# A change to a kernel

A Trainium2 kernel in Tile for eight cores. Each change is traced through the code before it is run; then its result is given, and at the end why.

## The inputs

From the reference program:

~~~python
kernel_name = 'mk_seq_preln_d1_jaxref_r4_07a966'
~~~

The reference program's inputs, by name, type and shape, before any split over the cores:

~~~text
L0_attn_x: bfloat16 [4, 512, 512]
L0_attn_Wq: bfloat16 [512, 512]
L0_attn_bq: bfloat16 [512]
L0_attn_Bq: bfloat16 [16, 512]
L0_attn_Aq: bfloat16 [512, 16]
L0_attn_Wk: bfloat16 [512, 512]
L0_attn_bk: bfloat16 [512]
L0_attn_Bk: bfloat16 [16, 512]
L0_attn_Ak: bfloat16 [512, 16]
L0_attn_Wv: bfloat16 [512, 512]
L0_attn_bv: bfloat16 [512]
L0_attn_Bv: bfloat16 [16, 512]
L0_attn_Av: bfloat16 [512, 16]
L0_attn_Wo: bfloat16 [512, 512]
L0_attn_bo: bfloat16 [512]
L0_attn_Bo: bfloat16 [16, 512]
L0_attn_Ao: bfloat16 [512, 16]
L0_ffn_w_gate: bfloat16 [512, 2048]
L0_ffn_w_up: bfloat16 [512, 2048]
L0_ffn_w_down: bfloat16 [2048, 512]
~~~

## The kernel

This version passes the check below.

~~~python
from concourse import mybir
import concourse.bass as bass
from concourse.libnrt import PhysicalAddress, get_dma_mask_from_physical
from concourse.replica_groups import logical_to_physical_core_id
from concourse.masks import make_identity
BF = mybir.dt.bfloat16
F32 = mybir.dt.float32
ALU = mybir.AluOpType
ACTF = mybir.ActivationFunctionType
AX = mybir.AxisListType
Pool = mybir.EngineType.Pool
def input_shard_spec():
    s = {"L0_attn_x": (("core_a", "core_b"), None, None)}
    for n in "qkv":
        s["L0_attn_W" + n] = ("hbm", None)
        s["L0_attn_A" + n] = ("hbm", None)
        s["L0_attn_b" + n] = ("hbm",)
    return s
def _peer(arm, r):
    base = arm.logical - arm.logical % 8
    phys = logical_to_physical_core_id(base + r, arm.node_id_4)
    pa = PhysicalAddress.from_phys(phys, node_id=arm.node_id_4)
    return pa, get_dma_mask_from_physical(arm.pa.phys, phys)
def kernel(tc, ins, outs):
    nc = tc.nc
    out = outs[0]
    g = lambda n: ins["L0_attn_" + n]
    PE, DVE, ACT, GP, SP = nc.tensor, nc.vector, nc.scalar, nc.gpsimd, nc.sync
    SCALE = 32 ** -0.5
    U32 = mybir.dt.uint32
    U16 = mybir.dt.uint16
    with tc.sbuf_pool(name="c", bufs=1) as cp, tc.sbuf_pool(name="w", bufs=2) as wp, tc.psum_pool(name="ps", bufs=1) as pp:
        T = lambda shape, name, dt=BF: cp.tile(shape, dt, name=name)
        psA = lambda shape, name, dt=F32: pp.tile(shape, dt, name=name, tag="A", bufs=2)
        psS = lambda shape, name, dt=F32: pp.tile(shape, dt, name=name, tag="S", bufs=3)
        psV = lambda shape, name, dt=F32: pp.tile(shape, dt, name=name, tag="V", bufs=1)
        wn = T([128, 3, 2, 512], "wn")
        xnat = T([128, 4, 512], "xnat")
        bnat = T([96, 512], "bnat")
        bon = T([16, 512], "bon")
        boT = T([128, 4, 16], "boT")
        anat = T([128, 3, 2, 16], "anat")
        bcol = T([128, 3, 2, 1], "bcol")
        won = T([128, 4, 512], "won")
        aon = T([128, 4, 16], "aon")
        aoT = T([33, 512], "aoT")
        rcv = T([128, 2, 256], "rcv")
        every = T([128, 8, 2, 512], "every")
        ident = T([128, 128], "ident")
        ones = T([128, 512], "ones")
        neg1 = T([128, 128], "neg1")
        ax = T([128, 3, 2, 128], "ax")
        stt = T([128, 4, 32], "stt")
        toT = T([33, 256], "toT")
        mcs = [T([128, 128], "mc%d" % i) for i in range(3)]
        zero = lambda eng, ap: eng.memset(ap.bitcast(U32), 0)
        DVE.memset(ones[:], 1.0)
        zero(DVE, bnat[:])
        make_identity(nc, ident[:])
        GP.memset(neg1[:], -1.0)
        half = T([128, 4, 2], "half", F32)
        GP.memset(half[:, :, 0:1], -0.5)
        GP.memset(half[:, :, 1:2], 0.5)
        epst = T([128, 1], "epst", F32)
        GP.memset(epst[:], 1e-5)
        zero(GP, ax[:])
        zero(GP, stt[:])
        for m in mcs:
            zero(GP, m[:])
        zero(GP, rcv[:])
        zero(GP, every[:])
        zero(GP, aoT[0:32, :])
        zero(GP, toT[0:32, :])
        GP.memset(toT[32:33, :], 1.0)
        pid = SP.partition_id()
        h = pid % 2
        ACT.dma_start(out=wn[:, 0], in_=g("Wq")[:, :].rearrange("(t p) d -> p t d", p=128))
        xr = g("x")[0]
        SP.dma_start(out=xnat[:, 0:2], in_=xr[bass.ds((1 - h) * 256, 256), :].rearrange("(t p) d -> p t d", p=128))
        SP.dma_start(out=xnat[:, 2:4], in_=xr[bass.ds(h * 256, 256), :].rearrange("(t p) d -> p t d", p=128))
        for i, n in enumerate("qkv"):
            SP.dma_start(out=bnat[(0, 16, 64)[i]:(0, 16, 64)[i] + 16, :], in_=g("B" + n)[:, :])
        SP.dma_start(out=wn[:, 1], in_=g("Wk")[:, :].rearrange("(t p) d -> p t d", p=128))
        for i, n in enumerate("qkv"):
            SP.dma_start(out=anat[:, i], in_=g("A" + n)[:, :].rearrange("(t p) r -> p t r", p=128))
        SP.dma_start(out=wn[:, 2], in_=g("Wv")[:, :].rearrange("(t p) d -> p t d", p=128))
        for i, n in enumerate("qkv"):
            SP.dma_start(out=bcol[:, i], in_=g("b" + n)[:].rearrange("(t p o) -> p t o", p=128, o=1))
        SP.dma_start(out=bon[:, 0:256], in_=g("Bo")[:, bass.ds(h * 256, 256)])
        SP.dma_start(out=bon[:, 256:512], in_=g("Bo")[:, bass.ds((1 - h) * 256, 256)])
        wov = g("Wo")
        SP.dma_start(out=won[:, :, 0:256], in_=wov[:, bass.ds(h * 256, 256)].rearrange("(t p) d -> p t d", p=128))
        SP.dma_start(out=won[:, :, 256:512], in_=wov[:, bass.ds((1 - h) * 256, 256)].rearrange("(t p) d -> p t d", p=128))
        SP.dma_start(out=aon[:], in_=g("Ao")[:, :].rearrange("(t p) r -> p t r", p=128))
        SP.dma_start(out=aoT[32:33, :], in_=g("bo")[:].rearrange("(o d) -> o d", o=1))
        wg = T([128, 4, 2048], "wg")
        wu = T([128, 4, 2048], "wu")
        wd = T([128, 4, 4, 512], "wd")
        wgv = ins["L0_ffn_w_gate"][:, :].rearrange("(t p) i -> p t i", p=128)
        wuv = ins["L0_ffn_w_up"][:, :].rearrange("(t p) i -> p t i", p=128)
        wdv = ins["L0_ffn_w_down"][:, :].rearrange("(b p a) d -> p b a d", p=128, a=4)
        for c in range(2):
            SP.dma_start(out=wg[:, :, c * 1024:(c + 1) * 1024], in_=wgv[:, :, c * 1024:(c + 1) * 1024])
            SP.dma_start(out=wu[:, :, c * 1024:(c + 1) * 1024], in_=wuv[:, :, c * 1024:(c + 1) * 1024])
            SP.dma_start(out=wd[:, 2 * c:2 * c + 2], in_=wdv[:, 2 * c:2 * c + 2])
        ACT.preload_act_table_set("natural_log_exp_and_others")
        with tc.collective(replica_groups=[list(range(8))], shared_outs=[every[:], rcv[:]], sems=3) as cc, tc.manual_schedule(engines={mybir.EngineType.PE, mybir.EngineType.Activation, mybir.EngineType.DVE}):
            p = psV([128, 512], "warm")
            for i in range(6):
                PE.matmul(p[:], ones[:, 0:128], ones[:], start=True, stop=True)
            wT = T([128, 4, 768], "wT")
            def wtr(i, eng):
                p = psS([128, 4, 256], "wtp", BF)
                for ot in range(2):
                    for dt in range(4):
                        PE.transpose(p[:, dt, ot * 128:ot * 128 + 128], wn[:, i, ot, dt * 128:dt * 128 + 128], ident[:])
                eng(wT[:, :, i * 256:(i + 1) * 256], p[:])
            xT = T([128, 4, 512], "xT")
            st6 = T([128, 4, 6], "st6", F32)
            mv = T([128, 4, 2], "mv", F32)
            wtr(0, ACT.copy)
            def xtr(c):
                xp = psA([128, 4, 256], "xtp", BF)
                for t in (2 * c, 2 * c + 1):
                    for dt in range(4):
                        PE.transpose(xp[:, dt, (t % 2) * 128:(t % 2) * 128 + 128], xnat[:, t, dt * 128:dt * 128 + 128], ident[:])
                    DVE.bn_stats(st6[:, t], xnat[:, t])
                for t in (2 * c, 2 * c + 1):
                    DVE.bn_aggr(mv[:, t], st6[:, t])
                ACT.copy(xT[:, :, c * 256:c * 256 + 256], xp[:])
            xtr(0)
            bT = T([128, 4, 96], "bT")
            p = psV([128, 4, 96], "btp", BF)
            for dt in range(4):
                PE.transpose(p[:, dt], bnat[:, dt * 128:dt * 128 + 128], ident[0:96, 0:96])
            ACT.copy(bT[:], p[:])
            xtr(1)
            wtr(1, DVE.tensor_copy)
            rs = T([128, 4, 2], "rs", F32)
            lnv = T([128, 4, 1], "lnv", F32)
            rhl = T([128, 4, 2], "rhl")
            ACT.activation(lnv[:], mv[:, :, 1:2], ACTF.Ln, bias=epst[:])
            rstd, std = rs[:, :, 0:1], rs[:, :, 1:2]
            ACT.activation(rstd, lnv[:], ACTF.Exp, scale=-0.5)
            ACT.activation(std, lnv[:], ACTF.Exp, scale=0.5)
            wtr(2, ACT.copy)
            DVE.tensor_copy(stt[:, :, 0:2], mv[:, :, 0:1].to_broadcast([128, 4, 2]))
            DVE.tensor_tensor(stt[:, :, 2:4], mv[:, :, 0:1].to_broadcast([128, 4, 2]), stt[:, :, 0:2], ALU.subtract)
            DVE.tensor_copy(rhl[:, :, 0:1], rstd)
            DVE.tensor_tensor(rhl[:, :, 1:2], rstd, rhl[:, :, 0:1], ALU.subtract)
            DVE.tensor_copy(stt[:, :, 4:5], std)
            DVE.tensor_tensor(stt[:, :, 5:6], std, stt[:, :, 4:5], ALU.subtract)
            lt = T([128, 512], "lt")
            lp = psA([128, 512], "ltp")
            qT = T([128, 2, 512], "qT")
            kT = T([128, 2, 512], "kT")
            v = T([128, 4, 256], "v")
            axT = T([128, 768], "axT")
            pj = {}
            def pmain(hg, i, ps):
                p = pj[hg, i] = ps([128, 512], "qkp")
                c0 = i * 256 + hg * 128
                def mm(dt):
                    PE.matmul(p[:], wT[:, dt, c0:c0 + 128], xT[:, dt], start=(dt == 0), stop=False)
                return [lambda dt=dt: mm(dt) for dt in range(4)]
            def pfin(hg, i):
                p = pj[hg, i]
                c0 = i * 256 + hg * 128
                PE.matmul(p[:], axT[:, c0:c0 + 128], lt[:], start=False, stop=True)
                DVE.tensor_tensor((qT, kT)[i][:, hg], p[:], rbc[:], ALU.mult)
            def vproj(t):
                p = psV([128, 256], "vp")
                for dt in range(4):
                    PE.matmul(p[:], xT[:, dt, t * 128:t * 128 + 128], wT[:, dt, 512:768], start=(dt == 0), stop=False)
                PE.matmul(p[:], lt[:, t * 128:t * 128 + 128], axT[:, 512:768], start=False, stop=True)
                ACT.activation(v[:, t], p[:], ACTF.Copy, scale=rs[:, t, 0:1])
            bw = psV([128, 112], "bw")
            def wsums(p, c, i):
                for ot in range(2):
                    for dt in range(4):
                        c0 = i * 256 + ot * 128
                        PE.matmul(p[:, c + ot:c + ot + 1], wT[:, dt, c0:c0 + 128], ones[:, 0:1], start=(dt == 0), stop=(dt == 3))
            wsums(bw, 96, 0)
            for dt in range(4):
                PE.matmul(bw[:, 0:96], ones[:, 0:128], bT[:, dt], start=(dt == 0), stop=(dt == 3))
            for dt in range(2):
                PE.matmul(lp[0:96, :], bT[:, dt], xT[:, dt], start=(dt == 0), stop=False)
            wsums(bw, 98, 1)
            for dt in range(2, 4):
                PE.matmul(lp[0:96, :], bT[:, dt], xT[:, dt], start=False, stop=(dt == 3))
            wsums(bw, 100, 2)
            for t in range(4):
                PE.matmul(lp[96:128, t * 128:t * 128 + 128], stt[:, t], ident[:], start=True, stop=True, tile_position=(0, 96))
            ACT.copy(lt[:], lp[:])
            p = psS([128, 512], "rbp")
            for t in range(4):
                for e in range(2):
                    PE.matmul(p[:, t * 128:t * 128 + 128], rhl[:, t, e:e + 1].to_broadcast([128, 128]), ident[:], start=(e == 0), stop=(e == 1))
            rbc = T([128, 512], "rbc", F32)
            ACT.copy(rbc[:], p[:])
            for f in pmain(0, 0, psS):
                f()
            ab = T([128, 3, 2, 16], "ab", F32)
            abs_ = T([128, 3, 2], "abs_", F32)
            wsn = T([128, 3, 2, 1], "wsn", F32)
            DVE.tensor_tensor(ab[:, 0:2], anat[:, 0:2], bw[:, 0:32].rearrange("p (w o r) -> p w o r", w=2, o=1).to_broadcast([128, 2, 2, 16]), ALU.mult)
            DVE.tensor_tensor(ab[:, 2:3], anat[:, 2:3], bw[:, 64:80].rearrange("p (w o r) -> p w o r", w=1, o=1).to_broadcast([128, 1, 2, 16]), ALU.mult)
            DVE.tensor_reduce(abs_[:], ab[:], AX.X, ALU.add)
            for w, r in ((0, 0), (1, 16), (0, 32), (1, 48), (2, 64)):
                GP.tensor_scalar(ax[:, w, :, r:r + 16], anat[:, w], 0.5, 0.0, ALU.mult, ALU.add)
            GP.tensor_copy(ax[:, :, :, 100:102], bcol[:].to_broadcast([128, 3, 2, 2]))
            def axstep(n, w0, w1, wsp):
                w = slice(w0, w1)
                if n == 0:
                    DVE.scalar_tensor_tensor(wsn[:, w, :, 0], abs_[:, w], -0.5, wsp.rearrange("p (w o) -> p w o", o=2), ALU.mult, ALU.subtract)
                elif n == 1:
                    DVE.tensor_copy(ax[:, w, :, 96:97], wsn[:, w])
                elif n == 2:
                    DVE.tensor_tensor(ax[:, w, :, 97:98], wsn[:, w], ax[:, w, :, 96:97], ALU.subtract)
                elif n == 3:
                    DVE.tensor_copy(ax[:, w, :, 98:100], ax[:, w, :, 96:98])
                else:
                    p = psV([128, (w1 - w0) * 256], "axp", BF)
                    for i in range(w0, w1):
                        for ot in range(2):
                            c0 = (i - w0) * 256 + ot * 128
                            PE.transpose(p[:, c0:c0 + 128], ax[:, i, ot], ident[:])
                    ACT.copy(axT[:, w0 * 256:w1 * 256], p[:])
            for n in range(5):
                axstep(n, 0, 3, bw[:, 96:102])
            DVE.tensor_tensor(lt[32:64, :], lp[0:32, :], lt[0:32, :], ALU.subtract)
            for f in pmain(0, 1, psS):
                f()
            pfin(0, 0)
            pfin(0, 1)
            snd = T([128, 2, 256], "snd")
            own = T([128, 2, 256], "own")
            UN = [(0, 0), (1, 0), (0, 1), (1, 1), (2, 0), (2, 1), (3, 0), (3, 1)]
            st = {}
            def S(u, j):
                qt, hg = UN[u]
                s = psS([128, 512], "s")
                r = slice(32 * j, 32 * j + 32)
                PE.matmul(s[:], qT[r, hg, qt * 128:qt * 128 + 128], kT[r, hg, :], start=True, stop=True)
                DVE.tensor_reduce(mcs[u % 3][:, 32 * j:32 * j + 1], s[:], AX.X, ALU.max)
            def mx(u, nf):
                mf = psS([128, 512], "mf")
                for i in range(nf):
                    PE.matmul(mf[:, 128:512], ones[:, 0:128], ones[:, 0:384], start=True, stop=True)
                mp = mf[:, 0:64].bitcast(BF)
                PE.transpose(mp, mcs[u % 3][:], ident[:])
                st[u, "m"] = wp.tile([128, 1, 128], BF, name="mT", bufs=3)
                ACT.copy(st[u, "m"][:, 0], mp)
            def fill(n):
                mf = psS([128, 512], "mf")
                for i in range(n):
                    PE.matmul(mf[:, 128:512], ones[:, 0:128], ones[:, 0:384], start=True, stop=True)
            def ST(u, pr, extra):
                qt, hg = UN[u]
                a = psA([128, 2, 4, 128], "a")
                m = st[u, "m"]
                for e in range(2):
                    j = 2 * pr + e
                    PE.matmul(a[:, e], neg1[32 * j:32 * j + 1, :], m[32 * j:32 * j + 1].to_broadcast([1, 4, 128]), start=True, stop=False, skip_group_check=True)
                for f in extra:
                    f()
                for kt in range(4):
                    for e in range(2):
                        j = 2 * pr + e
                        r = slice(32 * j, 32 * j + 32)
                        PE.matmul(a[:, e, kt], kT[r, hg, kt * 128:kt * 128 + 128], qT[r, hg, qt * 128:qt * 128 + 128], start=False, stop=(kt == 3), skip_group_check=True)
                P = wp.tile([128, 2, 4, 128], BF, name="P", bufs=4)
                st[u, pr] = P
                ACT.activation(P[:], a[:], ACTF.Exp, scale=SCALE)
            def PV(u):
                qt, hg = UN[u]
                ov = psV([128, 2, 128], "ov")
                for kt in range(4):
                    for j in range(4):
                        r = slice(32 * j, 32 * j + 32)
                        c0 = hg * 128 + 32 * j
                        PE.matmul(ov[r, 0], v[:, kt, c0:c0 + 32], st[u, j // 2][:, j % 2, kt], start=(kt == 0), stop=(kt == 3), tile_position=(0, 32 * j), skip_group_check=True)
                    for j in range(4):
                        r = slice(32 * j, 32 * j + 32)
                        PE.matmul(ov[r, 1], ones[:, 0:32], st[u, j // 2][:, j % 2, kt], start=False, stop=(kt == 3), tile_position=(0, 32 * j), skip_group_check=True)
                ls = wp.tile([128, 128], F32, name="ls")
                rc = wp.tile([128, 128], F32, name="rc")
                ACT.activation(ls[:], ov[:, 1], ACTF.Ln)
                ACT.activation(rc[:], ls[:], ACTF.Exp, scale=-1.0)
                st[u, "o"] = ov, rc
            def PVmul(u):
                qt, hg = UN[u]
                ov, rc = st[u, "o"]
                dst = (snd, own)[qt // 2]
                DVE.tensor_tensor(dst[:, hg, (qt % 2) * 128:(qt % 2) * 128 + 128], ov[:, 0], rc[:], ALU.mult)
            woT = T([128, 4, 512], "woT")
            def wotr(c):
                p = psS([128, 2, 512], "wop", BF)
                for dd in range(2):
                    for ot in range(4):
                        dt = 2 * c + dd
                        PE.transpose(p[:, dd, ot * 128:ot * 128 + 128], won[:, ot, dt * 128:dt * 128 + 128], ident[:])
                ACT.copy(woT[:, 2 * c:2 * c + 2], p[:])
            def aotr():
                p = psS([16, 512], "aop", BF)
                for ot in range(4):
                    PE.transpose(p[:, ot * 128:ot * 128 + 128], aon[:, ot], ident[:])
                ACT.activation(aoT[0:16, :], p[:], ACTF.Copy, scale=0.5)
                p = psS([128, 4, 16], "bop", BF)
                for dt in range(4):
                    PE.transpose(p[:, dt], bon[:, dt * 128:dt * 128 + 128], ident[0:16, 0:16])
                ACT.copy(boT[:], p[:])
            src = lambda dt: own[:, dt] if dt < 2 else rcv[:, dt - 2]
            x1 = T([128, 2, 512], "x1", F32)
            xn2 = T([128, 2, 512], "xn2")
            x2T = T([128, 4, 256], "x2T")
            s2 = T([128, 2, 6], "s2", F32)
            mv2 = T([128, 2, 2], "mv2", F32)
            r2 = T([128, 2, 1], "r2", F32)
            def oproj(t):
                tk = slice(t * 128, t * 128 + 128)
                p = psV([16, 128], "top")
                for dt in range(4):
                    PE.matmul(p[:], boT[:, dt], src(dt)[:, tk], start=(dt == 0), stop=(dt == 3))
                ACT.copy(toT[0:16, tk], p[:])
                p = psS([128, 512], "op")
                for dt in range(4):
                    PE.matmul(p[:], src(dt)[:, tk], woT[:, dt], start=(dt == 0), stop=False)
                PE.matmul(p[:], toT[:, tk], aoT[:], start=False, stop=True)
                DVE.tensor_tensor(x1[:, t], p[:], xnat[:, 2 + t], ALU.add)
                DVE.bn_stats(s2[:, t], x1[:, t])
                DVE.bn_aggr(mv2[:, t], s2[:, t])
                GP.tensor_scalar(r2[:, t], mv2[:, t, 1:2], 1e-5, 0.0, ALU.add, ALU.add)
                GP.tensor_tensor(r2[:, t], r2[:, t], half[:, 0, 0:1], ALU.pow)
            def ln2(t):
                DVE.tensor_scalar(xn2[:, t], x1[:, t], mv2[:, t, 0:1], r2[:, t], ALU.subtract, ALU.mult)
            def x2tr(t):
                tk = slice(t * 128, t * 128 + 128)
                p = psV([128, 4, 128], "x2p", BF)
                for dt in range(4):
                    PE.transpose(p[:, dt], xn2[:, t, dt * 128:dt * 128 + 128], ident[:])
                (ACT.copy if t else DVE.tensor_copy)(x2T[:, :, tk], p[:])
            hs = T([128, 2, 4, 4, 128], "hs")
            pdl = {}
            def gu(t, b):
                tk = slice(t * 128, t * 128 + 128)
                pd = psA([128, 2, 4, 128], "pd")
                for i, w in enumerate((wg, wu)):
                    for a in range(4):
                        for dt in range(4):
                            PE.matmul(pd[:, i, a], w[:, dt, b * 512 + a:b * 512 + 512:4], x2T[:, dt, tk], start=(dt == 0), stop=(dt == 3))
                pdl[t, b] = pd
            def gv(t, b):
                pd = pdl[t, b]
                W = lambda n, k: wp.tile([128, k, 128], BF, name=n)
                sg, hh, ha, mk, hi, lo, th = W("sg", 4), W("hh", 4), W("ha", 4), W("mk", 4), W("hi", 2), W("lo", 2), W("th", 2)
                ACT.activation(sg[:], pd[:, 0], ACTF.Silu)
                DVE.tensor_tensor(hh[:], sg[:], pd[:, 1], ALU.mult)
                DVE.tensor_scalar(ha[:].bitcast(U16), hh[:].bitcast(U16), 0x7FFF, None, ALU.bitwise_and)
                pend.append((t, b, hh, ha, mk, hi, lo, th))
            pend = []
            def sel():
                if not pend:
                    return
                t, b, hh, ha, mk, hi, lo, th = pend.pop(0)
                DVE.tensor_tensor(hi[:], ha[:, 0:2], ha[:, 2:4], ALU.max)
                DVE.tensor_tensor(lo[:], ha[:, 0:2], ha[:, 2:4], ALU.min)
                DVE.tensor_tensor(th[:, 0], hi[:, 0], hi[:, 1], ALU.min)
                DVE.tensor_tensor(th[:, 1], lo[:, 0], lo[:, 1], ALU.max)
                DVE.tensor_tensor(th[:, 0], th[:, 0], th[:, 1], ALU.max)
                DVE.tensor_tensor(mk[:], ha[:], th[:, 0:1].to_broadcast([128, 4, 128]), ALU.is_ge)
                DVE.tensor_tensor(hs[:, t, b], hh[:], mk[:], ALU.mult)
            mine = T([128, 2, 512], "mine")
            ov_ = out[:, :, :].rearrange("b l d -> (b l) d").rearrange("(r t p) d -> p r t d", r=8, p=128)
            def down(t, b):
                if b == 0:
                    st["d", t] = psS([128, 512], "dp")
                p = st["d", t]
                for a in range(4):
                    PE.matmul(p[:], hs[:, t, b, a], wd[:, b, a], start=(b == 0 and a == 0), stop=(b == 3 and a == 3))
                if b < 3:
                    return
                DVE.tensor_tensor(mine[:, t], p[:], x1[:, t], ALU.add)
                for arm in tc.SwitchCoreId([Pool]):
                    r = arm.logical % 8
                    if r:
                        pa, mask = _peer(arm, 0)
                        cc.remote_dma(every[:, r, t], mine[:, t], remote_sem=cc.sems[1 + t], pid=pa.pnc, routing_id=pa.rid, dma_engine_mask=mask)
                    else:
                        tot = 0
                        for q in range(1, 8):
                            phys = logical_to_physical_core_id(arm.logical - arm.logical % 8 + q, arm.node_id_4)
                            tot += get_dma_mask_from_physical(phys, arm.pa.phys).bit_count()
                        cc.wait_inc(cc.sems[1 + t], tot, acquire=[every[:, :, t]])
                SP.dma_start(out=ov_[:, 0, t], in_=mine[:, t])
                SP.dma_start(out=ov_[:, 1:4, t], in_=every[:, 1:4, t])
                (ACT if t else SP).dma_start(out=ov_[:, 4:8, t], in_=every[:, 4:8, t])
            f = pmain(1, 0, psA)
            for x in f:
                x()
            S(0, 0)
            S(0, 1)
            wotr(0)
            S(0, 2)
            pfin(1, 0)
            f = pmain(1, 1, psA)
            f[0]()
            f[1]()
            S(0, 3)
            f[2]()
            f[3]()
            S(1, 2)
            mx(0, 0)
            S(1, 3)
            pfin(1, 1)
            fill(4)
            ST(0, 0, [])
            vproj(0)
            fill(2)
            S(1, 0)
            vproj(1)
            S(1, 1)
            fill(2)
            ST(0, 1, [lambda: S(2, 2)])
            vproj(2)
            fill(2)
            S(2, 3)
            vproj(3)
            mx(1, 6)
            S(2, 0)
            wotr(1)
            S(2, 1)
            for u in range(1, 8):
                n = u < 6
                if u == 7:
                    oproj(0)
                ST(u, 0, ([lambda: S(u + 2, 2)] if n else []) + ([lambda: PVmul(u - 2)] if 1 < u < 7 else []) + ([lambda: S(u + 2, 3)] if n else []))
                if u < 7:
                    mx(u + 1, 5 if u < 3 else 3)
                else:
                    fill(2)
                ST(u, 1, [lambda j=j: S(u + 2, j) for j in (0, 1)] if n else [])
                PV(u - 1)
                if u == 4:
                    aotr()
                if u == 5:
                    for arm in tc.SwitchCoreId([Pool]):
                        r = arm.logical % 8
                        pa, mask = _peer(arm, r ^ 1)
                        cc.remote_dma(rcv[:], snd[:], remote_sem=cc.sems[0], pid=pa.pnc, routing_id=pa.rid, dma_engine_mask=mask)
                        cc.wait_inc(cc.sems[0], mask.bit_count(), acquire=[rcv[:]])
                if u >= 6:
                    PVmul(u - 1)
                if u == 7:
                    ln2(0)
            fill(2)
            x2tr(0)
            PV(7)
            ACT.preload_act_table_set("silu_and_others")
            PVmul(7)
            gu(0, 0)
            oproj(1)
            gu(0, 1)
            gv(0, 0)
            ln2(1)
            gu(0, 2)
            gv(0, 1)
            sel()
            gu(0, 3)
            x2tr(1)
            gv(0, 2)
            sel()
            down(0, 0)
            gu(1, 0)
            gv(0, 3)
            sel()
            down(0, 1)
            gu(1, 1)
            gv(1, 0)
            sel()
            sel()
            down(0, 2)
            gu(1, 2)
            gv(1, 1)
            sel()
            down(0, 3)
            gv(1, 2)
            sel()
            gu(1, 3)
            gv(1, 3)
            sel()
            for b in range(4):
                down(1, b)
~~~

## The check

Each version is built for the chip and then run in the instruction-level simulator with its race detector on. The run must end, and the outputs must be finite and agree with the reference within bounds. A version can fail by a data race, a semaphore race, a deadlock, NaN or inf, wrong values, a read of memory that it has not written, or a refusal by the build. The simulator fills memory that was never written with NaN and refuses most reads of bytes that still belong to an earlier tile. Tile gives a tile its slot at its first write; tiles of one tag take their slots in the order in which the code first writes them, while other ready work may be reordered; a deadlock over slots is found when the kernel is built. The race detector takes semaphore waits and drains, with what follows from them, as order. Queue order serves between TensorE's matmuls and transposes, except in the row-tile case below; on another engine it does not order a compute instruction's write after an earlier compute instruction's read, whatever the distance. It also counts as data races, when nothing orders them, two engines on one PSUM bank and 32-partition quadrant, reads included; two matmuls from different row tiles of one tiling mode into one bank and quadrant; and two Pool instructions in which different Q7 cores both read or both write the same 16 partitions, the cores being counted from each operand's start partition. A wait on an engine's compute instruction covers its earlier compute instructions. Most reads of SBUF or PSUM bytes last written under another tensor's name are refused, padding included.

## Change 1, to the kernel above

~~~diff
--- before.py
+++ after.py
@@ -317,9 +317,10 @@
             s2 = T([128, 2, 6], "s2", F32)
             mv2 = T([128, 2, 2], "mv2", F32)
             r2 = T([128, 2, 1], "r2", F32)
+            l2 = T([128, 1], "l2", F32)
             def oproj(t):
                 tk = slice(t * 128, t * 128 + 128)
-                p = psV([16, 128], "top")
+                p = psS([16, 128], "top")
                 for dt in range(4):
                     PE.matmul(p[:], boT[:, dt], src(dt)[:, tk], start=(dt == 0), stop=(dt == 3))
                 ACT.copy(toT[0:16, tk], p[:])
@@ -330,13 +331,17 @@
                 DVE.tensor_tensor(x1[:, t], p[:], xnat[:, 2 + t], ALU.add)
                 DVE.bn_stats(s2[:, t], x1[:, t])
                 DVE.bn_aggr(mv2[:, t], s2[:, t])
-                GP.tensor_scalar(r2[:, t], mv2[:, t, 1:2], 1e-5, 0.0, ALU.add, ALU.add)
-                GP.tensor_tensor(r2[:, t], r2[:, t], half[:, 0, 0:1], ALU.pow)
+                if t:
+                    GP.tensor_scalar(r2[:, t], mv2[:, t, 1:2], 1e-5, 0.0, ALU.add, ALU.add)
+                    GP.tensor_tensor(r2[:, t], r2[:, t], half[:, 0, 0:1], ALU.pow)
             def ln2(t):
+                if not t:
+                    ACT.activation(l2[:], mv2[:, t, 1:2], ACTF.Ln, bias=epst[:])
+                    ACT.activation(r2[:, t], l2[:], ACTF.Exp, scale=-0.5)
                 DVE.tensor_scalar(xn2[:, t], x1[:, t], mv2[:, t, 0:1], r2[:, t], ALU.subtract, ALU.mult)
             def x2tr(t):
                 tk = slice(t * 128, t * 128 + 128)
-                p = psV([128, 4, 128], "x2p", BF)
+                p = psS([128, 4, 128], "x2p", BF)
                 for dt in range(4):
                     PE.transpose(p[:, dt], xn2[:, t, dt * 128:dt * 128 + 128], ident[:])
                 (ACT.copy if t else DVE.tensor_copy)(x2T[:, :, tk], p[:])
@@ -432,15 +437,19 @@
             S(2, 1)
             for u in range(1, 8):
                 n = u < 6
-                if u == 7:
-                    oproj(0)
                 ST(u, 0, ([lambda: S(u + 2, 2)] if n else []) + ([lambda: PVmul(u - 2)] if 1 < u < 7 else []) + ([lambda: S(u + 2, 3)] if n else []))
                 if u < 7:
                     mx(u + 1, 5 if u < 3 else 3)
-                else:
-                    fill(2)
+                if u == 6:
+                    PV(5)
+                    PVmul(5)
+                if u == 7:
+                    oproj(0)
                 ST(u, 1, [lambda j=j: S(u + 2, j) for j in (0, 1)] if n else [])
-                PV(u - 1)
+                if u == 7:
+                    ln2(0)
+                if u != 6:
+                    PV(u - 1)
                 if u == 4:
                     aotr()
                 if u == 5:
@@ -449,43 +458,39 @@
                         pa, mask = _peer(arm, r ^ 1)
                         cc.remote_dma(rcv[:], snd[:], remote_sem=cc.sems[0], pid=pa.pnc, routing_id=pa.rid, dma_engine_mask=mask)
                         cc.wait_inc(cc.sems[0], mask.bit_count(), acquire=[rcv[:]])
-                if u >= 6:
-                    PVmul(u - 1)
-                if u == 7:
-                    ln2(0)
-            fill(2)
-            x2tr(0)
+            PVmul(6)
             PV(7)
             ACT.preload_act_table_set("silu_and_others")
+            x2tr(0)
             PVmul(7)
             gu(0, 0)
+            gv(0, 0)
+            sel()
             oproj(1)
             gu(0, 1)
-            gv(0, 0)
+            gv(0, 1)
             ln2(1)
+            sel()
             gu(0, 2)
-            gv(0, 1)
+            gv(0, 2)
+            x2tr(1)
             sel()
             gu(0, 3)
-            x2tr(1)
-            gv(0, 2)
+            gv(0, 3)
             sel()
             down(0, 0)
             gu(1, 0)
-            gv(0, 3)
+            gv(1, 0)
             sel()
             down(0, 1)
             gu(1, 1)
-            gv(1, 0)
-            sel()
+            gv(1, 1)
             sel()
             down(0, 2)
             gu(1, 2)
-            gv(1, 1)
+            gv(1, 2)
             sel()
             down(0, 3)
-            gv(1, 2)
-            sel()
             gu(1, 3)
             gv(1, 3)
             sel()
~~~

### Trace

1. Hunks in order.
- New `l2 = T([128, 1], "l2", F32)`: 4 bytes per partition of SBUF.
- `top` in `oproj` moves from tag V to tag S.
- `oproj`: the two `GP` lines that make `r2[:, t]` run for t=1 only.
- `ln2(0)`: ACT `Ln` then `Exp` now make `r2[:, 0]` through `l2`.
- `x2p` moves from V to S.
- Unit loop: `oproj(0)` moves between ST(7,0) and ST(7,1). PV(5) and PVmul(5) move before ST(6,1). `ln2(0)` moves after ST(7,1). `fill(2)` goes away.
- After the loop: PVmul(6), PV(7), table preload, x2tr(0), PVmul(7).
- FFN part: each `gv` moves up to its `gu`, with one `sel()` each.

2. PSUM size. Tag A holds 2 slots of `[128, 2, 4, 128]` F32 = 4096 B, so 4 banks. Tag S holds 3 banks and V holds 1, giving 8. `top` is 512 B per partition and `x2p` is 4·128·2 = 1024 B. Both fit an S bank, so no slot grows. SBUF grows by one small column; no sum is needed.

3. Is every PV and PVmul run once, in order? PV(0..4) run at u=1..5 through `if u != 6: PV(u - 1)`. PV(5) runs at u=6 in the middle, PV(6) at u=7, and PV(7) after the loop. PVmul(0..4) come from the extras at u=2..6, PVmul(5) at u=6, PVmul(6) and PVmul(7) after. The lambdas run inside the same trip, so `u` is right. Each occurs exactly once.

4. Can the single V slot lock? Its sequence is now ov(4), ov(5), ov(6), ov(7). ov(5) is first written after ST(6,0), whose extra is PVmul(4), the last reader of ov(4). ov(6) follows PVmul(5). ov(7) follows PVmul(6), now just before `PV(7)`. Each releasing DVE instruction depends only on earlier PE and ACT work, so no cycle arises.

5. P slots, `bufs=4`. ST(6,0) takes the slot of P(4,0), freed by PV(4) at u=5. ST(6,1) takes that of P(4,1). ST(7,0) and ST(7,1) take those of unit 5, freed by PV(5) at u=6. At ST(7,1) the live tiles are (6,0), (6,1), (7,0), (7,1): exactly four. PV(6) comes after ST(7,1) and needs no new P. `rc` has two slots: rc(6) reuses rc(4), read by PVmul(4); rc(7) reuses rc(5), read by PVmul(5). Both reads come earlier.

6. Does `oproj(0)` read `own` before it is written? It reads columns 0:128, qt=2, which are units 4 and 5: `UN[4] = (2, 0)`, `UN[5] = (2, 1)`. PVmul(4) and PVmul(5) both precede it at u=6. Units 6 and 7 write columns 128:256, so the later PVmul(6) does not touch the bytes read. `rcv` is acquired by the Pool wait in the u=5 block. The sent `snd` needs units 0..3, and PVmul(3) is in ST(5,0), before that block. `boT` and `aoT` come from `aotr()` at u=4, and `woT` from `wotr(0)` and `wotr(1)`.

7. Engine order at u=7, with PE, ACT and DVE in code order.
- PE: ST(7,0), top, op, ST(7,1), PV(6), PV(7), x2p.
- ACT: Exp(7,0), copy toT, Exp(7,1), Ln l2, Exp r2, Ln and Exp of unit 6, those of unit 7, preload.
- DVE: x1, bn_stats, bn_aggr, xn2, PVmul(6), x2T copy, PVmul(7).

Could ACT `Ln` of mv2 wait on DVE while DVE waits on later ACT work? bn_aggr needs only `op`, which needs the earlier toT copy. xn2 waits for ACT Exp r2, which is ahead of unit 6's Ln in the ACT queue. PV(7) waits for PVmul(6), which needs rc(6), issued earlier on ACT. x2p waits for xn2. All edges go backward in code order.

8. Tag S sequence: mf(7), top, op, x2p(0), top, op, x2p(1), dp(0), dp(1). Readers are ACT for mf and top, DVE for op and x2p(0), ACT for x2p(1). Each tile is drained before the third later one. dp(0) stays live from down(0,0) to down(0,3), and no other S tile is first written in between. dp(1) takes another slot.

9. Does the move to S upset accumulation bits or bank sharing? `top` starts with `start=(dt == 0)`. By the Trainium skill's PSUM page such a matmul clears the bits over its bank and written quadrants, so stale bits from mf or S tiles do no harm. Transposes overwrite. The bits of a quadrant's inactive partitions that `top` sets are cleared again by the full `op` or `dp` start. Live tiles do not share a bank, and a slot is reused only after its reader is waited for, which also separates the row tiles of S() from these writes. `p[:]` of top covers 16×128, all written; `x2p` has its four blocks all written.

10. New operands. `l2[:]` is [128,1] and `mv2[:, t, 1:2]` is [128,1]; both are SBUF F32. `bias=epst[:]` was set by `GP.memset(epst[:], 1e-5)`. `l2` is written by Ln before Exp reads it under the same name; this ACT-to-ACT dependence on one named tile is tracked, with its wait generated. `r2[:, 0]` is now written only by ACT and `r2[:, 1]` only by Pool: disjoint 4-byte columns. exp(-0.5·ln(var+eps)) is the required reciprocal root. The ScalarE page puts exp errors in the order of hundreds of ULP, roughly 2e-5 relative, well below bf16 rounding of xn2.

11. Is the right table active? `natural_log_exp_and_others` holds both Ln and Exp. The preload of `silu_and_others` follows PV(7)'s last Exp, and ln2(0) ran at u=7. ln2(1) still uses Pool `pow`. Later ACT work is Silu and copies, and the skill says copy is in every set.

12. FFN trips. The `pend` list gets one entry per gv and loses one per sel: (0,0), (0,1) after ln2(1), (0,2) after x2tr(1), (0,3), then (1,0) to (1,3). Eight pushes, eight pops. down(0,0) follows the sel of (0,3), so all `hs[:, 0, b]` exist. The last loop `down(1, b)` follows the sel of (1,3). gu(1,0) follows x2tr(1).

13. A slots: pd(0,0) reuses a(7,0) and pd(0,1) reuses a(7,1). pd(0,2) follows gv(0,0), and so on up to pd(1,3) after gv(1,1). ACT Silu reads `pd[:, 0]`, one bank; DVE reads `pd[:, 1]`, the other bank, after `sg`. No collision appears. Between gu(0,0) and gu(0,1), oproj(1) needs PVmul(6) and PVmul(7), both earlier.

14. DVE meets ln2(1) after hh(0,1). It waits for Pool's r2[:,1], which depends on bn_aggr(1), earlier on DVE. PE's x2tr(1) waits for that xn2, with ACT's Silu(0,2) ahead of its copy and fed by gu(0,2), already issued. No cycle. The removed `fill` calls wrote tiles that nobody reads.

15. The remote blocks keep their semaphores, counts and order, and their sent buffers are complete beforehand. The riskiest access is oproj(0)'s read of `own` columns 0:128, closed by the moved `PVmul(5)` at u=6. A remaining small risk is a top-2 flip in the mask from the altered rounding of r2. The forecast is a pass.

Verdict before the run: it passes the check (chance of passing: 89 in 100).

### Result

The version passed the check.

## Why change 1 passed

A near version deadlocked:

~~~text
concourse.bass_interp.DeadlockException: Deadlock detected!
Tile x2p_2176 (needed by I-2177, InstMatmult from kernel.py::346) is waiting for a slot of tag 'V' of pool 'ps' (bufs=1); all of that tag's slots are held by ov_2138.
If the tiles on a line above must be live at the same time, raise bufs= for their tag or give some of them another tag.
Core 0, ins I-2178, InstMatmult from kernel.py::346 deadlocked waiting for instruction I-2177, InstMatmult from kernel.py::346 to start in instruction I-2178
Core 0, ins I-2179, InstMatmult from kernel.py::346 deadlocked waiting for instruction I-2178, InstMatmult from kernel.py::346 to start in instruction I-2179
[cut]
~~~

From that version to this one:

~~~diff
--- before.py
+++ after.py
@@ -321,5 +321,5 @@
             def oproj(t):
                 tk = slice(t * 128, t * 128 + 128)
-                p = psV([16, 128], "top")
+                p = psS([16, 128], "top")
                 for dt in range(4):
                     PE.matmul(p[:], boT[:, dt], src(dt)[:, tk], start=(dt == 0), stop=(dt == 3))
@@ -342,5 +342,5 @@
             def x2tr(t):
                 tk = slice(t * 128, t * 128 + 128)
-                p = psV([128, 4, 128], "x2p", BF)
+                p = psS([128, 4, 128], "x2p", BF)
                 for dt in range(4):
                     PE.transpose(p[:, dt], xn2[:, t, dt * 128:dt * 128 + 128], ident[:])
~~~

The easiest place to break is the new order `PV(7)`, `x2tr(0)`, `PVmul(7)`. `PV(7)` fills an `ov` tile in the single V slot, and only `PVmul(7)`, on DVE, reads it last. `x2tr(0)` comes in between, and its drain `DVE.tensor_copy` stands ahead of `PVmul(7)` in DVE's code order, which `tc.manual_schedule` covers. What keeps it right is `p = psS([128, 4, 128], "x2p", BF)`: tag S has three slots, and the `top` and `op` tiles before it are drained by earlier ACT and DVE instructions.

With `psV` there, the transpose waits for a V slot, the slot waits for `PVmul(7)`, and `PVmul(7)` waits behind the copy of that transpose. The message shows the first of these waits: `x2p_2176` waits for tag 'V', held by `ov_2138`, which by the code order is unit 7's tile. The other two waits follow from the code. The rule, from the message and the code, is that a tile in a one-slot tag cannot be written until the holder's last reader has run.

`top` moved too, but in V it would follow `PVmul(5)` for t=0 and `PVmul(7)` for t=1, so its hunk likely does not bear (not run alone). The kernel before the change kept `x2p` in V safely because `x2tr(0)` stood before `PV(7)` and after `PVmul(6)`.

On a chip. No chip run of this version is shown, and a pass in the simulator leaves that open.

The trace in hindsight. The forecast was right. Steps 4, 7 and 8 decide it: V holds only `ov` tiles in the tail, DVE runs the x2T copy before PVmul(7), and S tiles drain in order. None says that `x2p` left in V would have closed a cycle, and step 15 ranks the read of `own` as riskiest instead.

Step 6 is false in "acquired by the Pool wait": by default `cc.wait_inc` executes nothing on Pool and only declares the count; the core's later reads of `rcv` wait for it. The conclusion there stands.

On step 15's doubt, the result shows for the checked inputs only that any top-2 flip from the new rounding of `r2` stays within the bounds.

To carry over. When a change reorders calls that share a one-slot PSUM tag under a manual schedule, check that the holder's last reader is issued before the next tile's first write, and that this reader does not sit behind the next tile's own drain on its engine.
